# A change to a kernel

A Trainium2 kernel in raw Bass for eight cores. Each change is traced through the code before it is run; then its result is given, and at the end why.

## The inputs

From the reference program:

~~~python
kernel_name = 'mk_perceiver_d1_seqx_r2_bfb7d6'
~~~

The reference program's inputs, by name, type and shape, before any split over the cores:

~~~text
x: float32 [16, 64, 512]
ctx_768: float32 [16, 512, 384]
L0_xattn_Wq: float32 [512, 512]
L0_xattn_bq: float32 [512]
L0_xattn_Wk: float32 [384, 512]
L0_xattn_bk: float32 [512]
L0_xattn_Wv: float32 [384, 512]
L0_xattn_bv: float32 [512]
L0_xattn_Wo: float32 [512, 512]
L0_xattn_bo: float32 [512]
L0_attn_w_qkv: float32 [512, 3072]
L0_attn_w_out: float32 [1024, 512]
L0_attn_b_out: float32 [512]
L0_attn_ln_gamma: float32 [512]
L0_attn_ln_beta: float32 [512]
L0_ffn_W_fc: float32 [2048, 512]
L0_ffn_b_fc: float32 [2048]
L0_ffn_A_fc: float32 [16, 512]
L0_ffn_B_fc: float32 [2048, 16]
L0_ffn_W_proj: float32 [512, 2048]
L0_ffn_b_proj: float32 [512]
L0_ffn_A_proj: float32 [16, 2048]
L0_ffn_B_proj: float32 [512, 16]
~~~

## The kernel

This version passes the check below. Parts that the changes do not touch are left out, as marked.

~~~python
from contextlib import ExitStack
import numpy as np
import concourse.bass as bass
from concourse import mybir
from concourse.alu_op_type import AluOpType as ALU
ACT = mybir.ActivationFunctionType
F32 = mybir.dt.float32
F32R = mybir.dt.float32r
I32 = mybir.dt.int32
X, XY = mybir.AxisListType.X, mybir.AxisListType.XY
MAX = bass.bass_isa.ReduceOp.max
CORES = 8
P = 128
DMA = 16
BANK = 512
SBUF_FROM, SBUF_TO = 16512, 229144
B, Q, S, D, C = 2, 64, 512, 512, 384
TOK = B * Q
DC, CC, SC = D // P, C // P, S // P
HEADS, LHEADS, DH = 16, 32, 32
PAIRS = HEADS // 2
INNER = LHEADS * DH
G = INNER // P
F = 2048
FT = F // P
R = 16
LR = 32
SCALE = DH ** -0.5
CLAMP = 10000.0
REST = 1792
RESTS = 14
RING = 6
BY_VECTOR = (0, 6, 10)
VW = DH + 1
BY_SCALAR = 10
NANS = B * PAIRS + RESTS - len(BY_VECTOR)
QMAX = 127.0
MAGIC = 1.5 * 2.0 ** 23
LORA = 2.0
NORM_EPS = (1e-5, 1e-5, 1e-6, 1e-5)
PIECES = (4, 5, 0, 1, 2, 3)
class Arena:
    def __init__(self, nc, at, to):
        self.nc, self.at, self.to = nc, at, to
    def place(self, name, shape, dtype=F32):
        size = 4 * int(np.prod(shape[1:]))
        t = self.nc.alloc_sbuf_tensor_at(name, shape, dtype, offset=self.at)
        self.last = self.at
        self.at += -(-size // 32) * 32
        assert self.at <= self.to, (name, self.at, self.to)
        return t
    def over(self, name, shape, dtype):
        return self.nc.alloc_sbuf_tensor_at(name, shape, dtype, offset=self.last)
def perceiver(nc, a, out):
    with ExitStack() as st:
        def sem(name):
            return st.enter_context(nc.semaphore(name))
        pairs = [st.enter_context(nc.psum_tensor(f"banks{i}", [P, 2, BANK], F32)) for i in range(4)]
# ... lines 59 to 97 left out
        bfc_raw = act_of.over("bfc_raw", [3 * LR, F], F32)
        h_high, h_low = act_of.place("h_high", [P, FT, TOK], F32R), act_of.place("h_low", [P, FT, TOK], F32R)
        aT = act_of.place("aT", [P, DC, 2 * R], F32R)
        b_fc, b_pj = act_of.place("b_fc", [3 * LR, F], F32R), act_of.place("b_pj", [3 * LR, D], F32R)
# ... lines 102 to 104 left out
        bpj_raw = act_of.over("bpj_raw", [3 * LR, D], F32)
# ... lines 106 to 135 left out
        qkT = latent.place("qkT", [P, 2 * G, TOK])
        lvals = [latent.place(f"lvals{b}", [P, LHEADS // 2, 2, DH]) for b in range(B)]
        lprobs = latent.place("lprobs", [P, G, 4, Q])
        lprobsT = latent.place("lprobsT", [P, LHEADS // 2, TOK])
# ... lines 140 to 142 left out
        U, S_ps, T_ps, O_ps = ([pair[:, i, :] for i in range(2)] for pair in pairs)
        lscore_banks = (pairs[0], pairs[3])
# ... lines 145 to 156 left out
        half_seen, moments_ready, eps_added, rstd_ready, xn_ready, xn_turned, xnT_ready = sem("half_seen"), sem("moments_ready"), sem("eps_added"), sem("rstd_ready"), sem("xn_ready"), sem("xn_turned"), sem("xnT_ready")
# ... lines 158 to 162 left out
        nan_step, nan_summed = sem("nan_step"), sem("nan_summed")
        uniform_summed, uniform_copied, uniform_turned, uniform_ready, outs_turned, at_biased, at_ready = (sem(n) for n in ("uniform_summed", "uniform_copied", "uniform_turned", "uniform_ready", "outs_turned", "at_biased", "at_ready"))
        y_ready, x_biased, x_ready, beta_added = sem("y_ready"), sem("x_biased"), sem("x_ready"), sem("beta_added")
        piece_ready, piece_copied, lvals_zeroed, lvals_ready = sem("piece_ready"), sem("piece_copied"), sem("lvals_zeroed"), sem("lvals_ready")
        lscores_ready, lmax_ready, shifted, lexp_done = (sem(n) for n in ("lscores_ready", "lmax_ready", "shifted", "lexp_done"))
        lsum_step, lnormed, lturned, lturned_copied, lpv_ready, louts_ready = (sem(n) for n in ("lsum_step", "lnormed", "lturned", "lturned_copied", "lpv_ready", "louts_ready"))
        bout_split, y2_ready, y2_step = sem("bout_split"), sem("y2_ready"), sem("y2_step")
        part_seen, wmax_ready, allmax_ready, scale_step = sem("part_seen"), sem("wmax_ready"), sem("allmax_ready"), sem("scale_step")
        fc_rounded, fc_ready, pj_rounded, pj_ready = sem("fc_rounded"), sem("fc_ready"), sem("pj_rounded"), sem("pj_ready")
        a_high, a_low, b_high, b_low = (sem(n) for n in ("a_high", "a_low", "b_high", "b_low"))
        u_ready, u_step, u_packed, u_summed = (sem(n) for n in ("u_ready", "u_step", "u_packed", "u_summed"))
        xT_is_high, xT_is_low = sem("xT_is_high"), sem("xT_is_low")
        h_ready, gelu_done, h_turned, h_is_high, h_is_low = (sem(n) for n in ("h_ready", "gelu_done", "h_turned", "h_is_high", "h_is_low"))
# ... lines 176 to 178 left out
        UNITS = [(kind, b, u) for b in range(B) for kind in ("keys", "values") for u in range(DC)]
        BESIDE = {0: [6], 1: [7], **{n: [n + 6] for n in range(2, 10)}}
        SEEN_BESIDE_BY_ACT = {1: (2,), 2: (3,), 3: (4,), 4: (5,), 6: (8,), 7: (9,), 8: (12,), 9: (13,)}
        SEEN_BESIDE_BY_DVE = {0: 0, 6: 6, 8: 10}
        WK_PARTS = slice(0, P), slice(P, 2 * P), slice(2 * P, D)
        def own(e):
            return slice(64 * e, 64 * e + 64)
        def unit_bank(w):
            return (U + S_ps)[w] if w < DC else U[w % 2]
        def used_up(w):
            kind, b, u = UNITS[w]
            return (k_low, 2 * (4 * b + u + 1)) if kind == "keys" else (v_ready, 4 * b + u + 1)
        def seen(i):
            pairs_before = sum(i >= v for v in BY_VECTOR)
            if any(i in (v, v + 1) for v in BY_VECTOR):
                return seen_by_dve, pairs_before
            return seen_by_act, i + 1 - 2 * pairs_before
        def turned_copied(n):
            return (copied_by_dve, n + 1) if n < BY_SCALAR else (copied_by_act, n + 1 - BY_SCALAR)
        def output_half(i):
            return slice((1 - i) * D // 2, (2 - i) * D // 2)
        def by_chunk(ap):
            return ap.rearrange("p (c n) -> p c n", c=4)
        def turned_norm(half):
            return norm_banks[half][:, 0:2 * P].rearrange("p (c n) -> p c n", c=2)
        def latent_values(k, b, e):
            to = lvals[b][64 * e:64 * e + 64, 8 * k:8 * k + 8, e, :]
            return to, S_ps[k][64 * b:64 * b + 64, :].rearrange("p (j e d) -> p j e d", j=8, e=2)[:, :, e, :]
        def octet(o):
            return lprobs[:, 4 * (o // 2):4 * (o // 2) + 4, 2 * (o % 2):2 * (o % 2) + 2, :]
        def queries(r):
            return qT[32 * r:32 * r + 32].rearrange("p c (b q) -> p c b q", b=B)
        def high_queries(r, at_rows):
            by_half = q_high[32 * at_rows:32 * at_rows + 32].rearrange("p (c i) b n -> p c i b n", i=2)
            return by_half[:, :, r // 2, :, (r % 2) * Q:(r % 2 + 1) * Q]
        @block.sync
        def _(sp):
            sp.dma_start(wk_raw[:, :, WK_PARTS[0]], a["wk"][:, :, WK_PARTS[0]]).then_inc(wk_loaded[0], DMA)
            for c in range(CC):
                sp.dma_start(ctx_raw[0][:, c, :], a["ctx"][:, 0, c, :]).then_inc(ctx0_loaded[c], DMA)
            for i in (1, 2):
                sp.dma_start(wk_raw[:, :, WK_PARTS[i]], a["wk"][:, :, WK_PARTS[i]]).then_inc(wk_loaded[i], DMA)
            sp.dma_start(resid[:], a["x"]).then_inc(x_loaded, DMA)
            sp.dma_start(col_biases[:], a["col_biases"]).then_inc(cols_loaded, DMA)
            sp.dma_start(wv_raw[:], a["wv"]).then_inc(wv_loaded, DMA)
            sp.dma_start(wq[:], a["wq"]).then_inc(wq_loaded, DMA)
            sp.dma_start(ctx_raw[1][:], a["ctx"][:, 1]).then_inc(ctx1_loaded, DMA)
            for i in range(RESTS):
                if i >= RING:
                    sp.wait_ge(*seen(i - RING))
                sp.dma_start(rest[(i + 2) % RING][:], a["rest"][:, i * REST:(i + 1) * REST]).then_inc(rest_loaded[(i + 2) % RING], DMA)
                if i == 8:
                    sp.dma_start(wo[:], a["wo"]).then_inc(wo_loaded, DMA)
                    sp.dma_start(bo_rows[:], a["bo"].partition_broadcast(P)).then_inc(bo_loaded, DMA)
            for piece, last in zip(PIECES, (9, 9, 11, 12, 13, 13)):
                sp.wait_ge(*seen(last))
                if last > 10:
                    sp.wait_ge(*seen(11))
                sp.dma_start(wqkv[:, piece], a["wqkv"][:, piece]).then_inc(wqkv_loaded[piece], DMA)
            sp.wait_ge(q_ready, 1)
            sp.dma_start(bout_row[:], a["b_out"].unsqueeze(0)).then_inc(rows_loaded, DMA)
            for n, t in (("gamma", gamma_rows), ("beta", beta_rows), ("b_proj", bproj_rows)):
                sp.dma_start(t[:], a[n].partition_broadcast(P)).then_inc(rows_loaded, DMA)
            sp.dma_start(aT_raw[:], a["aT"]).then_inc(lora_loaded, DMA)
            sp.wait_ge(unit_ready, len(UNITS))
            for i in range(4):
                sp.dma_start(wfc_raw[:, i, :], a["wfc"][:, i, :]).then_inc(wfc_loaded[i], DMA)
            sp.wait_ge(scores_ready, B * PAIRS)
            for i in range(4):
                sp.dma_start(wpj_raw[:, 4 * i:4 * i + 4, 0:D], a["wpj"][:, 4 * i:4 * i + 4, :]).then_inc(wpj_loaded[i], DMA)
            sp.dma_start(wout[:], a["wout"]).then_inc(wout_loaded, DMA)
            sp.wait_ge(piece_ready, 6)
            sp.dma_start(bfc_raw[:], a["b_fc"]).then_inc(b_loaded, DMA)
            sp.dma_start(bpj_raw[:], a["b_pj"]).then_inc(b_loaded, DMA)
            for i in range(2):
                sp.wait_ge(o_ready, i + 1)
                cols = output_half(i)
                sp.dma_start(out[:, cols], o_rows[:, cols]).then_inc(stored, DMA)
            sp.wait_ge(stored, 2 * DMA)
        @block.gpsimd
        def _(pool):
            pool.memset(ident[:], 0.0).then_inc(ident_ready, 1)
            pool.wait_ge(ident_ready, 1)
            pool.affine_select(out=ident[:], in_=ident[:], compare_op=ALU.not_equal, fill=1.0, base=0,
                               pattern=[[-1, P]], channel_multiplier=1).then_inc(ident_ready, 1)
            pool.memset(q_high[:].bitcast(F32), 0.0).then_inc(consts_set, 1)
            pool.memset(q_low[:].bitcast(F32), 0.0).then_inc(consts_set, 1)
            pool.memset(power[:], -0.5).then_inc(consts_set, 1)
            pool.memset(lowest[:], -CLAMP).then_inc(consts_set, 1)
            for b in range(B):
                pool.memset(vals[b][:, :, :, DH:VW], 1.0).then_inc(consts_set, 1)
            pool.wait_ge(consts_set, 6)
            def invert_deviation(k):
                pool.wait_ge(eps_added, k + 1)
                pool.tensor_tensor(rstd[:], variance[:], power[:], ALU.pow).then_inc(rstd_ready, 1)
            invert_deviation(0)
            pool.wait_ge(bo_loaded, DMA)
            pool.wait_ge(xn_ready, 2)
            pool.tensor_tensor(resid[:], resid[:], bo_rows[:], ALU.add).then_inc(x_biased, 1)
            invert_deviation(1)
            pool.wait_ge(pv_ready, B * PAIRS)
            for b in range(B):
                pool.memset(lvals[b][:], 0.0).then_inc(lvals_zeroed, 1)
            pool.wait_ge(xn_ready, 4)
            pool.wait_ge(rows_loaded, 4 * DMA)
            pool.tensor_tensor(resid[:], resid[:], beta_rows[:], ALU.add).then_inc(beta_added, 1)
            def whole_max(w):
                pool.wait_ge(wmax_ready, w + 1)
                pool.partition_all_reduce(allmax[:, w:w + 1], wmax[:, w:w + 1], P, MAX).then_inc(allmax_ready, 1)
            whole_max(0)
            whole_max(1)
            def low_rows(t, raw, k):
                rows, cols = slice(2 * LR, 3 * LR), slice(k * BANK, (k + 1) * BANK)
                pool.tensor_tensor(t[rows, cols], raw[rows, cols], t[rows, cols].bitcast(F32), ALU.subtract).then_inc(b_low, 1)
            pool.wait_ge(allmax_ready, 2)
            for k in range(F // BANK):
                pool.wait_ge(b_high, k // 2 + 1)
                low_rows(b_fc, bfc_raw, k)
            pool.wait_ge(b_low, F // BANK)
            invert_deviation(2)
            invert_deviation(3)
            pool.wait_ge(xn_ready, 6)
            pool.tensor_tensor(resid[:], resid[:], bproj_rows[:], ALU.add).then_inc(beta_added, 1)
            pool.wait_ge(beta_added, 2)
            pool.wait_ge(b_high, 3)
            low_rows(b_pj, bpj_raw, 0)
        @block.scalar
        def _(act):
            def see_rest(i):
                k = seen(i)[1]
                act.wait_ge(rest_loaded[(i + 2) % RING], (i // RING + 1) * DMA)
                act.activation(rest[(i + 2) % RING][:], rest[(i + 2) % RING][:], ACT.Copy, scale=0.0,
                               accum_out=nansum[:, B * PAIRS + k - 1:B * PAIRS + k]).then_inc(seen_by_act, 1)
            def unit(w):
# ... lines 313 to 317 left out
                else:
                    act.copy(vals[b][:, u, :, 0:DH], unit_bank(w)[:].rearrange("p (h d) -> p h d", h=HEADS)).then_inc(v_ready, 1)
            def take_norm(k):
                for half in range(2):
                    act.wait_ge(xn_turned, 2 * k + half + 1)
                    act.copy(xnT[:, 2 * half:2 * half + 2, :], turned_norm(half)).then_inc(xnT_ready, 1)
            def exponentials(n):
                act.wait_ge(max_ready, n + 1)
                if n >= 2:
                    act.wait_ge(turned, n - 1)
                act.activation(bounds[n % 2][:], lowest[:], ACT.Exp, bias=negmax[n % 2][:])
                act.activation(probs[n % 2][:], S_ps[n % 2][:], ACT.Exp, bias=negmax[n % 2][:],
                               accum_out=nansum[:, n:n + 1]).then_inc(exp_done, 1)
            def high_keys_weights(part):
                act.wait_ge(wk_loaded[part], DMA)
                act.copy(wkh[:, :, WK_PARTS[part]], wk_raw[:, :, WK_PARTS[part]]).then_inc(wk_high, 1)
# ... lines 334 to 360 left out
            def copy_turned(n):
                act.wait_ge(turned, n + 1)
                act.wait_ge(pv_ready, n - 1)
                act.copy(probsT[n % 2][:], T_ps[n % 2][:]).then_inc(copied_by_act, 1)
            unit(5)
            for n in range(B * PAIRS):
# ... lines 367 to 375 left out
            act.wait_ge(y_ready, 2)
            act.copy(ones_row[:], ones[0:1, :]).then_inc(bout_split, 1)
            act.copy(bout_high[:], bout_row[:]).then_inc(bout_split, 1)
            take_norm(1)
            def piece(k):
                act.wait_ge(piece_ready, k + 1)
                i = (0, 2, 1, 3)[k]
                act.copy(qkT[:, 4 * i:4 * i + 4, :], by_chunk((S_ps + T_ps)[k][:])).then_inc(piece_copied, 1)
            def values(k):
                act.wait_ge(piece_ready, 5 + k)
                act.wait_ge(lvals_zeroed, B)
                for e in range(2):
                    to, bank = latent_values(k, 0, e)
                    act.copy(to, bank).then_inc(lvals_ready, 1)
            def lexp(o):
                act.wait_ge(shifted, o + 1)
                heads = octet(o).rearrange("p g r k -> p g (r k)")
                act.activation(heads, heads, ACT.Exp, scale=SCALE).then_inc(lexp_done, 1)
            def copy_lturned(o):
                act.wait_ge(lturned, o + 1)
                act.copy(lprobsT[:, 4 * o:4 * o + 4, :], by_chunk(T_ps[o % 2][:])).then_inc(lturned_copied, 1)
            def take_louts(half):
                act.wait_ge(lpv_ready, 2 * half + 2)
                act.copy(louts[:, 4 * half:4 * half + 4, :], by_chunk(S_ps[half][:])).then_inc(louts_ready, 1)
            def fc_round(i):
                act.activation(wfc_raw[:, i, :], wfc_raw[:, i, :], ACT.Copy, scale=winv[:, 0:1], bias=MAGIC).then_inc(fc_rounded, 1)
            def pj_round(i):
                act.activation(wpj_raw[:, 4 * i:4 * i + 4, 0:D], wpj_raw[:, 4 * i:4 * i + 4, 0:D], ACT.Copy, scale=winv[:, 1:2], bias=MAGIC).then_inc(pj_rounded, 1)
            piece(0)
            piece(1)
            act.wait_ge(scale_step, 3)
            piece(2)
            fc_round(0)
            lexp(0)
            piece(3)
            lexp(1)
            fc_round(1)
            fc_round(2)
            values(0)
# ... lines 415 to 420 left out
            act.wait_ge(lora_loaded, DMA)
            act.copy(aT[:, :, 0:R], aT_raw[:, 0:DC]).then_inc(a_high, 1)
            act.copy(wpj[:, :, D:D + R], aT_raw[:, DC:]).then_inc(a_high, 1)
            fc_round(3)
            copy_lturned(2)
            copy_lturned(3)
            act.wait_ge(b_loaded, 2 * DMA)
            act.copy(b_fc[:, 0:F // 2], bfc_raw[:, 0:F // 2]).then_inc(b_high, 1)
            take_louts(1)
            act.copy(b_fc[:, F // 2:F], bfc_raw[:, F // 2:F]).then_inc(b_high, 1)
            act.copy(b_pj[:], bpj_raw[:]).then_inc(b_high, 1)
            act.wait_ge(scale_step, 6)
            for i in range(3):
# ... lines 434 to 439 left out
            def gelu(k):
                act.wait_ge(h_ready, k + 1)
                act.activation(h_rows[:, k * BANK:(k + 1) * BANK], (U + S_ps)[k][:], ACT.Gelu, scale=hscale[:]).then_inc(gelu_done, 1)
            def high(k):
                act.wait_ge(h_turned, k + 1)
                act.copy(h_high[:, 4 * k:4 * k + 4, :], by_chunk((T_ps + U)[k][:])).then_inc(h_is_high, 1)
# ... lines 446 to 452 left out
        def _(dve):
            def half_statistics(src, half):
                dve.bn_stats(stats[:, half, :], src).then_inc(half_seen, 1)
            def moments_of_halves(k):
                dve.wait_ge(half_seen, 2 * k + 2)
                dve.bn_aggr(moments[:], stats[:]).then_inc(moments_ready, 1)
                dve.wait_ge(moments_ready, k + 1)
                dve.tensor_scalar(variance[:], moments[:, 1:2], NORM_EPS[k], None, ALU.add).then_inc(eps_added, 1)
            def statistics(k):
                for half in range(2):
                    half_statistics(resid[:, half * D // 2:(half + 1) * D // 2], half)
                moments_of_halves(k)
                dve.wait_ge(rstd_ready, k + 1)
            def normalise():
                for half in range(2):
                    cols = slice(half * D // 2, (half + 1) * D // 2)
                    dve.tensor_scalar(xn[:, cols], resid[:, cols], moments[:, 0:1], rstd[:], ALU.subtract, ALU.mult).then_inc(xn_ready, 1)
            def low(dst, raw, high, done):
                dve.tensor_tensor(dst, raw, high.bitcast(F32), ALU.subtract).then_inc(done, 1)
            def unit(w):
                kind, b, u = UNITS[w]
                if kind == "keys":
                    dve.wait_ge(k_high, 2 * (4 * b + u + 1))
                    for e in range(2):
                        dve.scalar_tensor_tensor(keys[b][own(1 - e), 2 * u + e, :], unit_bank(w)[own(e), :], bk[own(e), u:u + 1],
                                                 keys[b][own(e), 2 * u + e, :].bitcast(F32), ALU.add, ALU.subtract).then_inc(k_low, 1)
            def see_rest(i):
                first, second = rest[(i + 2) % RING], rest[(i + 3) % RING]
                k = seen(i)[1]
                for n in (i, i + 1):
                    dve.wait_ge(rest_loaded[(n + 2) % RING], (n // RING + 1) * DMA)
                at_k = NANS - len(BY_VECTOR) + k - 1
                dve.scalar_tensor_tensor(first[:], first[:], 0.0, second[:], ALU.mult, ALU.mult, accum_out=nansum[:, at_k:at_k + 1]).then_inc(seen_by_dve, 1)
            dve.memset(ones[:], 1.0).then_inc(ones_set, 1)
            def low_keys_weights(part):
                dve.wait_ge(wk_high, part + 1)
                low(wkl[:, :, WK_PARTS[part]], wk_raw[:, :, WK_PARTS[part]], wkh[:, :, WK_PARTS[part]], wk_low)
# ... lines 490 to 511 left out
            def maximum(n):
                dve.wait_ge(scores_ready, n + 1)
                dve.tensor_reduce(rawmax[n % 2][:], S_ps[n % 2][:], X, ALU.max, negate=True).then_inc(rawmax_ready, 1)
                dve.wait_ge(rawmax_ready, n + 1)
                if n >= 2:
                    dve.wait_ge(exp_done, n - 1)
                dve.tensor_scalar(negmax[n % 2][:], rawmax[n % 2][:], CLAMP, -CLAMP, ALU.min, ALU.max).then_inc(max_ready, 1)
            def clamp(n):
                dve.wait_ge(exp_done, n + 1)
                dve.tensor_scalar(probs[n % 2][:], probs[n % 2][:], 1.0, bounds[n % 2][:], ALU.min, ALU.max).then_inc(clamped, 1)
            def copy_turned(n):
                dve.wait_ge(turned, n + 1)
                if n >= 2:
                    dve.wait_ge(pv_ready, n - 1)
                dve.tensor_copy(probsT[n % 2][:], T_ps[n % 2][:]).then_inc(copied_by_dve, 1)
# ... lines 527 to 536 left out
            def bias_outputs(g):
                b, half = g // 2, g % 2
                chunks = slice(2 * half, 2 * half + 2)
                dve.wait_ge(outs_turned, g + 1)
                dve.tensor_tensor(at[:, chunks, b, :], U[b][:, half * P:(half + 1) * P].rearrange("p (k q) -> p k q", k=2),
                                  bv[:, chunks].unsqueeze(2).to_broadcast((P, 2, Q)), ALU.add).then_inc(at_biased, 1)
            def choose(chunks, batches):
                shape = (P, chunks.stop - chunks.start, batches.stop - batches.start, Q)
                dve.copy_predicated(at[:, chunks, batches], T_ps[0][:, 0:1].bitcast(I32).unsqueeze(1).unsqueeze(2).to_broadcast(shape),
                                    uniform[:, chunks, batches].unsqueeze(3).to_broadcast(shape)).then_inc(at_ready, 1)
            N = B * PAIRS
# ... lines 548 to 600 left out
            def lmaximum(o):
                dve.wait_ge(lscores_ready, o + 1)
                s = lscore_banks[o % 2].rearrange("p r (g k) -> p r g k", g=G)[:, :, 4 * (o // 2):4 * (o // 2) + 4, :]
                dve.tensor_reduce(rowmax[o % 2][:], s, X, ALU.max).then_inc(lmax_ready, 1)
                dve.wait_ge(lmax_ready, o + 1)
                dve.tensor_tensor(octet(o).rearrange("p g r k -> p r g k"), s, rowmax[o % 2][:].unsqueeze(3).to_broadcast((P, 2, 4, Q)), ALU.subtract).then_inc(shifted, 1)
            def lnormalise(o):
                dve.wait_ge(lexp_done, o + 1)
                dve.tensor_reduce(rowsum[o % 2][:], octet(o), X, ALU.add).then_inc(lsum_step, 1)
                dve.wait_ge(lsum_step, 2 * o + 1)
                dve.reciprocal(rowsum[o % 2][:], rowsum[o % 2][:]).then_inc(lsum_step, 1)
                dve.wait_ge(lsum_step, 2 * o + 2)
                dve.tensor_tensor(octet(o), octet(o), rowsum[o % 2][:].unsqueeze(3).to_broadcast((P, 4, 2, Q)), ALU.mult).then_inc(lnormed, 1)
            def values(k):
                dve.wait_ge(piece_ready, 5 + k)
                dve.wait_ge(lvals_zeroed, B)
                for e in range(2):
                    to, bank = latent_values(k, 1, e)
                    dve.tensor_copy(to, bank).then_inc(lvals_ready, 1)
            def part_max(w, i, raw, loaded, axes=X):
                dve.wait_ge(loaded, DMA)
                dve.tensor_reduce(absmax[:, w, i:i + 1], raw, axes, ALU.max, apply_absolute_value=True).then_inc(part_seen, 1)
            def fc_part(i):
                part_max(0, i, wfc_raw[:, i, :], wfc_loaded[i])
            def fc_whole(i):
                dve.wait_ge(fc_rounded, i + 1)
                dve.tensor_scalar(wfc[:, i, :], wfc_raw[:, i, :], MAGIC, None, ALU.subtract).then_inc(fc_ready, 1)
            def pj_whole(i):
                dve.wait_ge(pj_rounded, i + 1)
                dve.tensor_scalar(wpj[:, 4 * i:4 * i + 4, 0:D], wpj_raw[:, 4 * i:4 * i + 4, 0:D], MAGIC, None, ALU.subtract).then_inc(pj_ready, 1)
            def pj_part(i):
                part_max(1, i, wpj_raw[:, 4 * i:4 * i + 4, 0:D], wpj_loaded[i], XY)
            def whole_max(w):
                dve.wait_ge(part_seen, 4 * w + 4)
                dve.tensor_reduce(wmax[:, w:w + 1], absmax[:, w, :], X, ALU.max).then_inc(wmax_ready, 1)
            def scales(w):
                dve.wait_ge(allmax_ready, w + 1)
                dve.tensor_scalar(wscale[:, w:w + 1], allmax[:, w:w + 1], 1.0 / QMAX, None, ALU.mult).then_inc(scale_step, 1)
                dve.wait_ge(scale_step, 3 * w + 1)
                dve.reciprocal(winv[:, w:w + 1], wscale[:, w:w + 1]).then_inc(scale_step, 1)
                dve.wait_ge(scale_step, 3 * w + 2)
                dve.tensor_scalar(wtwice[:, w:w + 1], winv[:, w:w + 1], LORA, None, ALU.mult).then_inc(scale_step, 1)
            for i in range(4):
                fc_part(i)
            whole_max(0)
            pj_part(0)
            scales(0)
            pj_part(1)
            lmaximum(0)
            lmaximum(1)
            lnormalise(0)
            lnormalise(1)
            pj_part(2)
            values(0)
            lmaximum(2)
            lmaximum(3)
            lnormalise(2)
            lnormalise(3)
            values(1)
            pj_part(3)
            whole_max(1)
            for i in range(3):
                fc_whole(i)
            dve.wait_ge(a_high, 2)
            low(aT[:, :, R:2 * R], aT_raw[:, 0:DC], aT[:, :, 0:R], a_low)
            low(wpj[:, :, D + R:D + 2 * R], aT_raw[:, DC:], wpj[:, :, D:D + R], a_low)
            scales(1)
            fc_whole(3)
            for half in range(2):
                dve.wait_ge(y2_ready, half + 1)
                half_statistics(y2_banks[half][:, 0:D // 2], half)
            moments_of_halves(2)
            dve.wait_ge(rows_loaded, 4 * DMA)
            for half in range(2):
                cols = slice(half * D // 2, (half + 1) * D // 2)
                dve.scalar_tensor_tensor(y_rows[:, cols], y2_banks[half][:, 0:D // 2], moments[:, 0:1], gamma_rows[:, cols], ALU.subtract, ALU.mult).then_inc(y2_step, 1)
            dve.wait_ge(y2_step, 2)
            dve.wait_ge(rstd_ready, 3)
# ... lines 679 to 684 left out
            for half in range(2):
                cols = slice(half * D // 2, (half + 1) * D // 2)
                dve.tensor_scalar(xn[:, cols], resid[:, cols], moments[:, 0:1], None, ALU.subtract).then_inc(xn_ready, 1)
            for half in range(2):
                dve.wait_ge(xT_is_high, half + 1)
                low(xT_low[:, 2 * half:2 * half + 2, :], turned_norm(half), xT_high[:, 2 * half:2 * half + 2, :], xT_is_low)
            dve.wait_ge(rstd_ready, 4)
            dve.tensor_scalar(hscale[:], rstd[:], wscale[:, 0:1], None, ALU.mult).then_inc(hscale_ready, 1)
            dve.tensor_scalar(unscale[:], variance[:].to_broadcast((P, LR)), rstd[:], winv[:, 0:1], ALU.mult, ALU.mult).then_inc(unscale_ready, 1)
            def pack(w, u, bank):
                dve.wait_ge(u_ready, w + 1)
                dve.wait_ge(u_step, 3 * w + 1)
                dve.tensor_scalar(u_raw[0:R, :], bank[0:R, 0:TOK], wtwice[0:R, w:w + 1], None, ALU.mult).then_inc(u_step, 1)
                dve.wait_ge(u_step, 3 * w + 2)
                dve.tensor_copy(u[0:LR, :], u_raw[:]).then_inc(u_step, 1)
                dve.tensor_copy(u[2 * LR:3 * LR, :], u_raw[:]).then_inc(u_packed, 1)
                dve.wait_ge(u_step, 3 * w + 3)
                low(u[LR:2 * LR, :], u_raw[:], u[0:LR, :], u_packed)
            pj_whole(0)
            dve.wait_ge(unscale_turned, 1)
            dve.tensor_copy(u_raw[:], T_ps[1][0:LR, 0:TOK]).then_inc(u_step, 1)
            pack(0, u_fc, O_ps[0])
            for i in range(1, 4):
# ... lines 708 to 712 left out
            dve.wait_ge(u_packed, 2)
            dve.tensor_reduce(u_rows[:], O_ps[0][:, D // 2:D // 2 + 2 * R].rearrange("p (i r) -> p r i", i=2), X, ALU.add).then_inc(u_step, 1)
            dve.wait_ge(beta_added, 2)
            dve.wait_ge(b_low, F // BANK + 1)
            dve.scalar_tensor_tensor(o_rows[:, output_half(0)], O_ps[0][:, 0:D // 2], wscale[:, 1:2], resid[:, output_half(0)], ALU.mult, ALU.add).then_inc(half_out, 1)
            pack(1, u_pj, S_ps[0])
            dve.wait_ge(half_out, 1)
            for i in range(2):
                cols = output_half(i)
                dve.wait_ge(z_ready, i + 1)
                dve.scalar_tensor_tensor(o_rows[:, cols], (S_ps[1], O_ps[1])[i][:, 0:D // 2], wscale[:, 1:2], (o_rows, resid)[i][:, cols], ALU.mult, ALU.add).then_inc(o_ready, 1)
        @block.tensor
        def _(pe):
# ... lines 726 to 745 left out
            def turn_norm(k):
                for half in range(2):
                    pe.wait_ge(xn_ready, 2 * k + half + 1)
                    for c in range(2):
                        at_c = (2 * half + c) * P
                        mm = pe.transpose(norm_banks[half][:, c * P:(c + 1) * P], xn[:, at_c:at_c + P], ident[:])
                    mm.then_inc(xn_turned, 1)
            def keep_warm(times, bank=S_ps[1]):
                for _ in range(times):
                    pe.matmul(bank[:, 0:P], ones[:], ones[:], start=True, stop=True)
# ... lines 756 to 799 left out
            def turn_outputs(g):
                b, half = g // 2, g % 2
                pe.wait_ge(out_taken, 2 * (g + 1))
                pe.transpose(U[b][:, half * P:(half + 1) * P], outs[:, b, half * P:(half + 1) * P], ident[:]).then_inc(outs_turned, 1)
            def uniform_values(c):
                pe.wait_ge(mean_ready, 1)
                pe.wait_ge(*used_up(len(UNITS) - 2))
                mm = pe.matmul(U[0][0:B, :], ctxmean[:, c, :], wv_raw[:, c, :], start=(c == 0), stop=(c == CC - 1))
                if c == CC - 1:
                    mm.then_inc(uniform_summed, 1)
            def turn_uniform():
                pe.wait_ge(uniform_copied, 1)
                for k in range(DC):
                    mm = pe.transpose(U[0][:, DC * Q + k * B:DC * Q + (k + 1) * B], uniform_rows[:, k * P:(k + 1) * P], ident[0:B, 0:B])
                mm.then_inc(uniform_turned, 1)
            def project_attention(half, chunks):
                for k in chunks:
                    mm = pe.matmul(y_banks[half][:, 0:D // 2], at[:, k].rearrange("p b q -> p (b q)"), wo[:, k, half * D // 2:(half + 1) * D // 2], start=(k == 0), stop=(k == DC - 1))
                    if k == DC - 1:
                        mm.then_inc(y_ready, 1)
            N = B * PAIRS
# ... lines 821 to 843 left out
            pe.wait_ge(nan_step, 2)
            pe.matmul(T_ps[0][:, 0:1], ones[:], anynan[:], start=True, stop=True).then_inc(nan_summed, 1)
            weighted_values(N - 1)
            pe.wait_ge(wo_loaded, DMA)
# ... lines 848 to 854 left out
            keep_warm(12)
            turn_norm(1)
            keep_warm(2)
            def piece(k, beside=None):
                pe.wait_ge(wqkv_loaded[PIECES[k]], DMA)
                for m in range(4):
                    for c in range(DC):
                        if k == 0 and m == 0 and c % 2 == 0:
                            pe.wait_ge(xnT_ready, 2 + c // 2 + 1)
                        mm = pe.matmul((S_ps + T_ps)[k][:, m * P:(m + 1) * P], wqkv[:, PIECES[k], c, m * P:(m + 1) * P], xnT[:, c, :], start=(c == 0), stop=(c == DC - 1))
                    if m == 3:
                        mm.then_inc(piece_ready, 1)
                    if beside is not None:
                        lscores(beside, m)
            def values(k, beside=None):
                pe.wait_ge(wqkv_loaded[PIECES[4 + k]], DMA)
                pe.wait_ge(piece_copied, k + 1)
                for c in range(DC):
                    mm = pe.matmul(S_ps[k][:], xnT[:, c, :], wqkv[:, PIECES[4 + k], c, :], start=(c == 0), stop=(c == DC - 1))
                    if c == DC - 1:
                        mm.then_inc(piece_ready, 1)
                    if beside is not None:
                        for quarter in ((), (0,), (1,), (2, 3))[c]:
                            lscores(beside, quarter)
            def lscores(half, quarter):
                pair = quarter // 2
                if quarter == 0:
                    pe.wait_ge(piece_copied, 2 * half + 2)
                    if half:
                        pe.wait_ge(shifted, 2)
                for g in range(4 * half + 2 * (quarter % 2), 4 * half + 2 * (quarter % 2) + 2):
                    for i in range(2):
                        rows = slice(32 * (2 * pair + i), 32 * (2 * pair + i) + 32)
                        for b in range(B):
                            toks = slice(b * Q, (b + 1) * Q)
                            mm = pe.matmul(lscore_banks[pair][64 * b:64 * b + 64, i, g * Q:(g + 1) * Q], qkT[rows, g, toks], qkT[rows, G + g, toks], start=True, stop=True)
                if quarter % 2:
                    mm.then_inc(lscores_ready, 1)
            def turn_lprobs(o):
                pe.wait_ge(lnormed, o + 1)
                if o >= 2:
                    pe.wait_ge(lturned_copied, o - 1)
                for i in range(4):
                    mm = pe.transpose(T_ps[o % 2][:, i * P:(i + 1) * P], octet(o)[:, i].rearrange("p r k -> p (r k)"), ident[:])
                mm.then_inc(lturned, 1)
            def lweighted(o):
                k = o // 2
                pe.wait_ge(lturned_copied, o + 1)
                pe.wait_ge(lvals_ready, 4 * k + 4)
                for i in range(4):
                    pair = (4 * (4 * k + i) + 2 * (o % 2)) // 2
                    for b in range(B):
                        dst = S_ps[k][64 * (o % 2):64 * (o % 2) + 64, i * TOK + b * Q:i * TOK + (b + 1) * Q]
                        mm = pe.matmul(dst, lvals[b][:, pair].rearrange("p e d -> p (e d)"), lprobsT[:, 4 * o + i, b * Q:(b + 1) * Q], start=True, stop=True)
                mm.then_inc(lpv_ready, 1)
            def project_latents(chunks, halves=(0, 1)):
                for half in halves:
                    cols = slice(half * D // 2, (half + 1) * D // 2)
                    for g in chunks:
                        if g == 0:
                            pe.wait_ge(shifted, 4)
                            pe.wait_ge(bout_split, 3)
                            pe.matmul(y2_banks[half][:, 0:D // 2], ones_row[:], bout_high[:, cols], start=True, stop=False)
                            pe.matmul(y2_banks[half][:, 0:D // 2], ones_row[:], bout_low[:, cols], start=False, stop=False)
                            pe.wait_ge(wout_loaded, DMA)
                        if g % 4 == 0:
                            pe.wait_ge(louts_ready, g // 4 + 1)
                        mm = pe.matmul(y2_banks[half][:, 0:D // 2], louts[:, g, :], wout[:, g, cols], start=False, stop=(g == G - 1))
                        if g == G - 1:
                            mm.then_inc(y2_ready, 1)
            piece(0)
            piece(1)
            piece(2)
            piece(3, beside=0)
            values(0, beside=1)
            turn_lprobs(0)
            turn_lprobs(1)
            values(1)
            lweighted(0)
            lweighted(1)
            project_latents(range(0, 2))
            turn_lprobs(2)
            turn_lprobs(3)
            project_latents(range(2, 3))
            lweighted(2)
            lweighted(3)
            project_latents(range(3, 8))
            keep_warm(14)
            turn_norm(2)
# ... lines 944 to 951 left out
            def add_lora(k):
                if k == 0:
                    pe.wait_ge(u_packed, 2)
                pe.wait_ge(b_low, k + 1)
                pe.matmul((U + S_ps)[k][:], u_fc[:], b_fc[:, k * BANK:(k + 1) * BANK], start=False, stop=True).then_inc(h_ready, 1)
            def turn_hidden(k):
                pe.wait_ge(gelu_done, k + 1)
                for i in range(4):
                    f = 4 * k + i
                    mm = pe.transpose((T_ps + U)[k][:, i * P:(i + 1) * P], h_rows[:, f * P:(f + 1) * P], ident[:])
                mm.then_inc(h_turned, 1)
            def project(k, half, chunks=range(4)):
                cols = slice(D // 2, D + 2 * R) if half == 0 else slice(0, D // 2)
                pe.wait_ge(pj_ready, k + 1)
                pe.wait_ge(h_is_low, k + 1)
                for f in (4 * k + i for i in chunks):
                    for n, part in enumerate((h_high, h_low)):
                        mm = pe.matmul(O_ps[half][:, 0:cols.stop - cols.start], part[:, f, :], wpj[:, f, cols], start=(f == 0 and n == 0), stop=(half == 0 and f == FT - 1 and n == 1))
                if half == 0 and f == FT - 1:
                    mm.then_inc(u_summed, 1)
            def output_lora(half):
                bank = (S_ps[1], O_ps[1])[half]
                pe.matmul(bank[:, 0:D // 2], u_pj[:], b_pj[:, output_half(half)], start=(half == 0), stop=True).then_inc(z_ready, 1)
            hidden(0)
            pe.wait_ge(unscale_ready, 1)
            pe.transpose(T_ps[1][0:LR, 0:TOK], unscale[:], ident[:]).then_inc(unscale_turned, 1)
            pe.wait_ge(a_low, 2)
            parts = [(aT[:, c, 0:R], x[:, c, :]) for x in (xT_high, xT_low) for c in range(DC)] + [(aT[:, c, R:2 * R], xT_high[:, c, :]) for c in range(DC)]
            for n, (low_rank, x) in enumerate(parts):
# ... lines 981 to 999 left out
            pe.wait_ge(u_step, 4)
            pe.transpose(S_ps[0][0:R, 0:TOK], u_rows[:], ident[:]).then_inc(u_ready, 1)
            project(2, 1)
            project(3, 1, range(2))
            pe.wait_ge(u_packed, 4)
            pe.wait_ge(b_low, F // BANK + 1)
            output_lora(0)
            project(3, 1, range(2, 4))
            output_lora(1)
SHAPES = {
# ... lines 1010 to 1014 left out
def chunks(w):
    return np.ascontiguousarray(w.reshape(-1, P, w.shape[1]).transpose(1, 0, 2))
def by_pair_group(v):
    return v.reshape(2, 4, 2, DH, *v.shape[1:]).swapaxes(1, 2).reshape(v.shape)
def pieces(w):
    blocks = w.reshape(DC, P, 6, BANK).transpose(1, 2, 0, 3)
    placed = np.empty_like(blocks)
    placed[:, list(PIECES)] = blocks[:, [0, 2, 1, 3, 4, 5]]
    return np.ascontiguousarray(placed)
def three_times(rows):
    padded = np.zeros((3, LR, rows.shape[1]), rows.dtype)
    padded[:, :len(rows)] = rows
    return padded.reshape(3 * LR, -1)
def columns(v):
    return v.reshape(DC, P).T
def kernel(x, ctx_768, L0_xattn_Wq, L0_xattn_bq, L0_xattn_Wk, L0_xattn_bk, L0_xattn_Wv, L0_xattn_bv, L0_xattn_Wo, L0_xattn_bo,
# ... lines 1031 to 1059 left out
    args = {name: nc.dram_tensor(f"{name}_dram", shape, F32, kind="ExternalInput").ap() for name, shape in SHAPES.items()}
    out = nc.dram_tensor("out_dram", (P, D), F32, kind="ExternalOutput").ap()
# ... lines 1062 to 1065 left out
~~~

## The check

Each version is built for the chip and then run in the instruction-level simulator with its race detector on. The run must end, and the outputs must be finite and agree with the reference within bounds. A version can fail by a data race, a semaphore race, a deadlock, NaN or inf, wrong values, a read of memory that it has not written, or a refusal by the build. The simulator fills memory that was never written with NaN and refuses most reads of bytes that still belong to an earlier tile.

## Change 1, to the kernel above

~~~diff
--- before.py
+++ after.py
@@ -163,13 +163,13 @@
         nan_step, nan_summed = sem("nan_step"), sem("nan_summed")
         uniform_summed, uniform_copied, uniform_turned, uniform_ready, outs_turned, at_biased, at_ready = (sem(n) for n in ("uniform_summed", "uniform_copied", "uniform_turned", "uniform_ready", "outs_turned", "at_biased", "at_ready"))
         y_ready, x_biased, x_ready, beta_added = sem("y_ready"), sem("x_biased"), sem("x_ready"), sem("beta_added")
-        piece_ready, piece_copied, lvals_zeroed, lvals_ready = sem("piece_ready"), sem("piece_copied"), sem("lvals_zeroed"), sem("lvals_ready")
+        piece_ready, piece_copied, lvals_zeroed, lvals_by_act, lvals_by_dve = (sem(n) for n in ("piece_ready", "piece_copied", "lvals_zeroed", "lvals_by_act", "lvals_by_dve"))
         lscores_ready, lmax_ready, shifted, lexp_done = (sem(n) for n in ("lscores_ready", "lmax_ready", "shifted", "lexp_done"))
         lsum_step, lnormed, lturned, lturned_copied, lpv_ready, louts_ready = (sem(n) for n in ("lsum_step", "lnormed", "lturned", "lturned_copied", "lpv_ready", "louts_ready"))
         bout_split, y2_ready, y2_step = sem("bout_split"), sem("y2_ready"), sem("y2_step")
         part_seen, wmax_ready, allmax_ready, scale_step = sem("part_seen"), sem("wmax_ready"), sem("allmax_ready"), sem("scale_step")
         fc_rounded, fc_ready, pj_rounded, pj_ready = sem("fc_rounded"), sem("fc_ready"), sem("pj_rounded"), sem("pj_ready")
-        a_high, a_low, b_high, b_low = (sem(n) for n in ("a_high", "a_low", "b_high", "b_low"))
+        a_high, a_low, b_high, bfc_low, bpj_low = (sem(n) for n in ("a_high", "a_low", "b_high", "bfc_low", "bpj_low"))
         u_ready, u_step, u_packed, u_summed = (sem(n) for n in ("u_ready", "u_step", "u_packed", "u_summed"))
         xT_is_high, xT_is_low = sem("xT_is_high"), sem("xT_is_low")
         h_ready, gelu_done, h_turned, h_is_high, h_is_low = (sem(n) for n in ("h_ready", "gelu_done", "h_turned", "h_is_high", "h_is_low"))
@@ -276,10 +276,10 @@
             pool.wait_ge(xn_ready, 2)
             pool.tensor_tensor(resid[:], resid[:], bo_rows[:], ALU.add).then_inc(x_biased, 1)
             invert_deviation(1)
+            pool.wait_ge(xn_ready, 4)
             pool.wait_ge(pv_ready, B * PAIRS)
             for b in range(B):
                 pool.memset(lvals[b][:], 0.0).then_inc(lvals_zeroed, 1)
-            pool.wait_ge(xn_ready, 4)
             pool.wait_ge(rows_loaded, 4 * DMA)
             pool.tensor_tensor(resid[:], resid[:], beta_rows[:], ALU.add).then_inc(beta_added, 1)
             def whole_max(w):
@@ -287,21 +287,14 @@
                 pool.partition_all_reduce(allmax[:, w:w + 1], wmax[:, w:w + 1], P, MAX).then_inc(allmax_ready, 1)
             whole_max(0)
             whole_max(1)
-            def low_rows(t, raw, k):
-                rows, cols = slice(2 * LR, 3 * LR), slice(k * BANK, (k + 1) * BANK)
-                pool.tensor_tensor(t[rows, cols], raw[rows, cols], t[rows, cols].bitcast(F32), ALU.subtract).then_inc(b_low, 1)
-            pool.wait_ge(allmax_ready, 2)
-            for k in range(F // BANK):
-                pool.wait_ge(b_high, k // 2 + 1)
-                low_rows(b_fc, bfc_raw, k)
-            pool.wait_ge(b_low, F // BANK)
             invert_deviation(2)
             invert_deviation(3)
             pool.wait_ge(xn_ready, 6)
             pool.tensor_tensor(resid[:], resid[:], bproj_rows[:], ALU.add).then_inc(beta_added, 1)
             pool.wait_ge(beta_added, 2)
             pool.wait_ge(b_high, 3)
-            low_rows(b_pj, bpj_raw, 0)
+            rows = slice(2 * LR, 3 * LR)
+            pool.tensor_tensor(b_pj[rows], bpj_raw[rows], b_pj[rows].bitcast(F32), ALU.subtract).then_inc(bpj_low, 1)
         @block.scalar
         def _(act):
             def see_rest(i):
@@ -386,7 +379,7 @@
                 act.wait_ge(lvals_zeroed, B)
                 for e in range(2):
                     to, bank = latent_values(k, 0, e)
-                    act.copy(to, bank).then_inc(lvals_ready, 1)
+                    act.copy(to, bank).then_inc(lvals_by_act, 1)
             def lexp(o):
                 act.wait_ge(shifted, o + 1)
                 heads = octet(o).rearrange("p g r k -> p g (r k)")
@@ -395,7 +388,7 @@
                 act.wait_ge(lturned, o + 1)
                 act.copy(lprobsT[:, 4 * o:4 * o + 4, :], by_chunk(T_ps[o % 2][:])).then_inc(lturned_copied, 1)
             def take_louts(half):
-                act.wait_ge(lpv_ready, 2 * half + 2)
+                act.wait_ge(lpv_ready, half + 1)
                 act.copy(louts[:, 4 * half:4 * half + 4, :], by_chunk(S_ps[half][:])).then_inc(louts_ready, 1)
             def fc_round(i):
                 act.activation(wfc_raw[:, i, :], wfc_raw[:, i, :], ACT.Copy, scale=winv[:, 0:1], bias=MAGIC).then_inc(fc_rounded, 1)
@@ -403,12 +396,12 @@
                 act.activation(wpj_raw[:, 4 * i:4 * i + 4, 0:D], wpj_raw[:, 4 * i:4 * i + 4, 0:D], ACT.Copy, scale=winv[:, 1:2], bias=MAGIC).then_inc(pj_rounded, 1)
             piece(0)
             piece(1)
+            piece(2)
+            lexp(0)
+            lexp(1)
             act.wait_ge(scale_step, 3)
-            piece(2)
             fc_round(0)
-            lexp(0)
             piece(3)
-            lexp(1)
             fc_round(1)
             fc_round(2)
             values(0)
@@ -616,7 +609,7 @@
                 dve.wait_ge(lvals_zeroed, B)
                 for e in range(2):
                     to, bank = latent_values(k, 1, e)
-                    dve.tensor_copy(to, bank).then_inc(lvals_ready, 1)
+                    dve.tensor_copy(to, bank).then_inc(lvals_by_dve, 1)
             def part_max(w, i, raw, loaded, axes=X):
                 dve.wait_ge(loaded, DMA)
                 dve.tensor_reduce(absmax[:, w, i:i + 1], raw, axes, ALU.max, apply_absolute_value=True).then_inc(part_seen, 1)
@@ -640,24 +633,27 @@
                 dve.reciprocal(winv[:, w:w + 1], wscale[:, w:w + 1]).then_inc(scale_step, 1)
                 dve.wait_ge(scale_step, 3 * w + 2)
                 dve.tensor_scalar(wtwice[:, w:w + 1], winv[:, w:w + 1], LORA, None, ALU.mult).then_inc(scale_step, 1)
+            def low_rows(k):
+                dve.wait_ge(b_high, k + 1)
+                rows, cols = slice(2 * LR, 3 * LR), slice(k * F // 2, (k + 1) * F // 2)
+                low(b_fc[rows, cols], bfc_raw[rows, cols], b_fc[rows, cols], bfc_low)
             for i in range(4):
                 fc_part(i)
             whole_max(0)
-            pj_part(0)
-            scales(0)
-            pj_part(1)
             lmaximum(0)
             lmaximum(1)
+            scales(0)
             lnormalise(0)
             lnormalise(1)
-            pj_part(2)
-            values(0)
+            pj_part(0)
             lmaximum(2)
             lmaximum(3)
+            values(0)
             lnormalise(2)
             lnormalise(3)
             values(1)
-            pj_part(3)
+            for i in range(1, 4):
+                pj_part(i)
             whole_max(1)
             for i in range(3):
                 fc_whole(i)
@@ -667,6 +663,7 @@
             scales(1)
             fc_whole(3)
             for half in range(2):
+                low_rows(half)
                 dve.wait_ge(y2_ready, half + 1)
                 half_statistics(y2_banks[half][:, 0:D // 2], half)
             moments_of_halves(2)
@@ -713,7 +710,7 @@
             dve.wait_ge(u_packed, 2)
             dve.tensor_reduce(u_rows[:], O_ps[0][:, D // 2:D // 2 + 2 * R].rearrange("p (i r) -> p r i", i=2), X, ALU.add).then_inc(u_step, 1)
             dve.wait_ge(beta_added, 2)
-            dve.wait_ge(b_low, F // BANK + 1)
+            dve.wait_ge(bpj_low, 1)
             dve.scalar_tensor_tensor(o_rows[:, output_half(0)], O_ps[0][:, 0:D // 2], wscale[:, 1:2], resid[:, output_half(0)], ALU.mult, ALU.add).then_inc(half_out, 1)
             pack(1, u_pj, S_ps[0])
             dve.wait_ge(half_out, 1)
@@ -855,7 +852,7 @@
             keep_warm(12)
             turn_norm(1)
             keep_warm(2)
-            def piece(k, beside=None):
+            def piece(k):
                 pe.wait_ge(wqkv_loaded[PIECES[k]], DMA)
                 for m in range(4):
                     for c in range(DC):
@@ -864,8 +861,6 @@
                         mm = pe.matmul((S_ps + T_ps)[k][:, m * P:(m + 1) * P], wqkv[:, PIECES[k], c, m * P:(m + 1) * P], xnT[:, c, :], start=(c == 0), stop=(c == DC - 1))
                     if m == 3:
                         mm.then_inc(piece_ready, 1)
-                    if beside is not None:
-                        lscores(beside, m)
             def values(k, beside=None):
                 pe.wait_ge(wqkv_loaded[PIECES[4 + k]], DMA)
                 pe.wait_ge(piece_copied, k + 1)
@@ -873,22 +868,19 @@
                     mm = pe.matmul(S_ps[k][:], xnT[:, c, :], wqkv[:, PIECES[4 + k], c, :], start=(c == 0), stop=(c == DC - 1))
                     if c == DC - 1:
                         mm.then_inc(piece_ready, 1)
-                    if beside is not None:
-                        for quarter in ((), (0,), (1,), (2, 3))[c]:
-                            lscores(beside, quarter)
-            def lscores(half, quarter):
-                pair = quarter // 2
-                if quarter == 0:
-                    pe.wait_ge(piece_copied, 2 * half + 2)
-                    if half:
-                        pe.wait_ge(shifted, 2)
-                for g in range(4 * half + 2 * (quarter % 2), 4 * half + 2 * (quarter % 2) + 2):
-                    for i in range(2):
-                        rows = slice(32 * (2 * pair + i), 32 * (2 * pair + i) + 32)
-                        for b in range(B):
-                            toks = slice(b * Q, (b + 1) * Q)
-                            mm = pe.matmul(lscore_banks[pair][64 * b:64 * b + 64, i, g * Q:(g + 1) * Q], qkT[rows, g, toks], qkT[rows, G + g, toks], start=True, stop=True)
-                if quarter % 2:
+                    if beside is not None and c == 1:
+                        lscores(beside)
+            def lscores(half):
+                pe.wait_ge(piece_copied, 2 * half + 2)
+                if half:
+                    pe.wait_ge(shifted, 2)
+                for pair in range(2):
+                    for g in range(4 * half, 4 * half + 4):
+                        for i in range(2):
+                            rows = slice(32 * (2 * pair + i), 32 * (2 * pair + i) + 32)
+                            for b in range(B):
+                                toks = slice(b * Q, (b + 1) * Q)
+                                mm = pe.matmul(lscore_banks[pair][64 * b:64 * b + 64, i, g * Q:(g + 1) * Q], qkT[rows, g, toks], qkT[rows, G + g, toks], start=True, stop=True)
                     mm.then_inc(lscores_ready, 1)
             def turn_lprobs(o):
                 pe.wait_ge(lnormed, o + 1)
@@ -897,15 +889,16 @@
                 for i in range(4):
                     mm = pe.transpose(T_ps[o % 2][:, i * P:(i + 1) * P], octet(o)[:, i].rearrange("p r k -> p (r k)"), ident[:])
                 mm.then_inc(lturned, 1)
-            def lweighted(o):
-                k = o // 2
-                pe.wait_ge(lturned_copied, o + 1)
-                pe.wait_ge(lvals_ready, 4 * k + 4)
+            def lweighted(k):
+                pe.wait_ge(lturned_copied, 2 * k + 2)
+                pe.wait_ge(lvals_by_act, 2 * k + 2)
+                pe.wait_ge(lvals_by_dve, 2 * k + 2)
                 for i in range(4):
-                    pair = (4 * (4 * k + i) + 2 * (o % 2)) // 2
                     for b in range(B):
-                        dst = S_ps[k][64 * (o % 2):64 * (o % 2) + 64, i * TOK + b * Q:i * TOK + (b + 1) * Q]
-                        mm = pe.matmul(dst, lvals[b][:, pair].rearrange("p e d -> p (e d)"), lprobsT[:, 4 * o + i, b * Q:(b + 1) * Q], start=True, stop=True)
+                        for o in (2 * k, 2 * k + 1):
+                            pair = (4 * (4 * k + i) + 2 * (o % 2)) // 2
+                            dst = S_ps[k][64 * (o % 2):64 * (o % 2) + 64, i * TOK + b * Q:i * TOK + (b + 1) * Q]
+                            mm = pe.matmul(dst, lvals[b][:, pair].rearrange("p e d -> p (e d)"), lprobsT[:, 4 * o + i, b * Q:(b + 1) * Q], start=True, stop=True)
                 mm.then_inc(lpv_ready, 1)
             def project_latents(chunks, halves=(0, 1)):
                 for half in halves:
@@ -925,19 +918,18 @@
             piece(0)
             piece(1)
             piece(2)
-            piece(3, beside=0)
+            lscores(0)
+            piece(3)
             values(0, beside=1)
             turn_lprobs(0)
             turn_lprobs(1)
             values(1)
             lweighted(0)
-            lweighted(1)
             project_latents(range(0, 2))
             turn_lprobs(2)
             turn_lprobs(3)
             project_latents(range(2, 3))
-            lweighted(2)
-            lweighted(3)
+            lweighted(1)
             project_latents(range(3, 8))
             keep_warm(14)
             turn_norm(2)
@@ -952,7 +944,7 @@
             def add_lora(k):
                 if k == 0:
                     pe.wait_ge(u_packed, 2)
-                pe.wait_ge(b_low, k + 1)
+                pe.wait_ge(bfc_low, k // 2 + 1)
                 pe.matmul((U + S_ps)[k][:], u_fc[:], b_fc[:, k * BANK:(k + 1) * BANK], start=False, stop=True).then_inc(h_ready, 1)
             def turn_hidden(k):
                 pe.wait_ge(gelu_done, k + 1)
@@ -1002,7 +994,7 @@
             project(2, 1)
             project(3, 1, range(2))
             pe.wait_ge(u_packed, 4)
-            pe.wait_ge(b_low, F // BANK + 1)
+            pe.wait_ge(bpj_low, 1)
             output_lora(0)
             project(3, 1, range(2, 4))
             output_lora(1)
~~~

### Trace

1. The hunks, in order.
- Semaphores: `lvals_ready` becomes `lvals_by_act` and `lvals_by_dve`; `b_low` becomes `bfc_low` and `bpj_low`.
- Pool: `pool.wait_ge(xn_ready, 4)` moves ahead of the `lvals` memsets. The four `b_fc` low rows, with their waits `allmax_ready` 2, `b_high` k//2+1 and `b_low` 4, go away. The `b_pj` low rows stay and raise `bpj_low`.
- Scalar: `values` raises `lvals_by_act`. `take_louts` waits `lpv_ready` half+1. `piece(2)`, `lexp(0)` and `lexp(1)` come ahead of the `scale_step` 3 wait.
- Vector: `values` raises `lvals_by_dve`. A new `low_rows(k)` works on 1024-column halves. `lmaximum(0)`/`(1)` precede `scales(0)`, `values(0)` follows `lmaximum(3)`, and `pj_part(1..3)` come late. The `o_rows` write waits `bpj_low` 1.
- Tensor: `piece` loses `beside`. `lscores(half)` is one block, called before `piece(3)` and at c == 1 of `values(0)`. `lweighted(k)` covers two octets. `add_lora` waits `bfc_low` k//2+1, and `output_lora(0)` waits `bpj_low` 1.

2. Split semaphores. Each new one has a single raising engine: Scalar, Vector, Vector, Pool. `values(k)` raises by 2 per engine, so after k = 0 each count is 2 and after k = 1 it is 4. `lweighted(k)` waits for 2k+2 on both, that is 2 then 4. The old wait on one count of 4k+4 mixed two engines; the new pair cannot be met by the wrong engine. Scalar's `values(1)` call lies in lines left out. `bfc_low` reaches 2, and `add_lora` asks for 1, 1, 2, 2. `bpj_low` reaches 1 and is waited at 1. The counts agree.

3. Pool. Does the earlier `xn_ready` 4 wait close a cycle? Its producer is the second normalisation on Vector, which needs `rstd_ready` 2, raised by `invert_deviation(1)` just above. `lvals_zeroed` is needed only by `values`, much later. No cycle. The removed `allmax_ready` 2 wait left Pool going to `invert_deviation(2)`, which waits `eps_added` 3. Vector raises that after `scales(1)`, which waited `allmax_ready` 2, so the reduction is complete anyway. The removed `b_low` 4 was a self-wait for work now on Vector. `b_pj[rows]` has all 512 columns, the old BANK slice exactly, and it still follows `b_high` 3.

4. Can Scalar, Vector and Tensor lock at the start of the latent part?
- Tensor: `piece(0)` to `piece(2)`, then `lscores(0)` waits `piece_copied` 2, from Scalar's first two pieces, which wait for nothing new.
- Scalar: `piece(2)` waits `piece_ready` 3, raised before `lscores(0)`; `lexp(0)` and `lexp(1)` wait `shifted` 1 and 2.
- Vector: after `whole_max(0)` it runs `lmaximum(0)` and `(1)`, waiting `lscores_ready` 1 and 2, then `scales(0)` on `allmax_ready` 1.
- Pool's reduction needs `wmax_ready` 1, already raised, plus earlier loads.
Scalar then gets `scale_step` 3, runs `fc_round(0)` and copies piece 3 at `piece_ready` 4. The chain runs out cleanly.

5. `lscores` indices. Half 0 uses g = 0..3; pair 0 writes U, pair 1 the O banks; one increment closes each pair, so the counts are 1, 2, then 3, 4 for half 1. `lmaximum(o)` reads `lscore_banks[o % 2]` at group 4*(o//2), which matches counts 1 to 4. Pieces 0 and 1 land in `qkT` 0:4 and 8:12, exactly the rows g and G+g of half 0. Half 1 waits `piece_copied` 4 and `shifted` 2.
Row tiles: the row group is 32*(2*pair+i), and the bank is i of that pair, so no two row groups share a bank. The Trainium skill's PSUM page warns of collisions between different row tiles in one bank; each row tile here has its own. The halves b sit on partitions 0:64 and 64:128.

6. Does `lscores(1)` inside `values(0)` disturb the open sum in `S_ps[0]`? It writes only U and O banks. The zero region of a `start=True` matmul is its own bank, so c = 2, 3 still add. While pair 1 is written, `lmaximum(2)` reads U only. Earlier users of U and O before `lscores(0)`: the `piece_copied` 2 wait is unchanged and follows `take_norm(1)` on Scalar, and the only added early start is the omission of `wqkv_loaded` for piece 3, which protects weights, not banks.

7. T banks. `turn_lprobs(0)` overwrites `T_ps[0]`, last read by Scalar's `piece(2)`. Tensor already waited `piece_copied` 4 in `lscores(1)`, which covers both T banks.

8. Early writes. `piece(2)` writes `qkT` 4:8 and `lmaximum(0)` writes `lprobs` without first having `scale_step` 3 or `allmax_ready` 1. Could old data under them still be in use? The arena starts are left out. `piece_ready` 3 implies `xnT_ready` 4, hence `xn_ready` 4 and everything Vector did before it. What the lost waits gave beyond that includes Pool's `lvals` memset, its read of `beta_rows`, and the reduction. `lvals` is placed beside `qkT` and `lprobs` in the same arena by successive `place` calls, so it is disjoint. `beta_rows` cannot be placed from the printed lines, so a small doubt stays.

9. `lweighted(0)`: i = 0, b = 0 gives o = 0 to partitions 0:64 and o = 1 to 64:128, columns 0:64; the last is i = 3, b = 1, o = 1. Every matmul is `start=True, stop=True`, so no sum is cut. All use the full 128 rows, so there are only column tiles. It waits `lturned_copied` 2. Before, `take_louts(0)` needed `lpv_ready` 2, thus `lturned_copied` 2 as well, so any order of the left-out Scalar lines that ran before still runs. The last matmul carries the increment, and matmuls complete in order, so `lpv_ready` half+1 means the whole bank.

10. Later Vector order. `lmaximum(2)`/`(3)` need only `lscores_ready` 4, which needs Scalar's `piece(3)` and nothing of Vector's `values(0)`. `values(0)` still comes before `lnormalise(2)`, whose `lexp_done` 3 comes from unseen lines. Moving `lmaximum` earlier only releases `lexp(2)` sooner. `part_seen` reaches 4, then 8 before `whole_max(1)`. `scales(1)` then follows Pool's second reduction.

11. `low_rows`. k = 0: rows 64:96, columns 0:1024, after `b_high` 1; k = 1: columns 1024:2048, after `b_high` 2. Scalar raises these after copying the same halves, and `b_loaded` was waited there. Operands are SBUF, both inputs start at partition 64, and the output matches its second input exactly.
Deadlock? `b_high` 1 needs `lturned` 4, hence `lnormed` 4, earlier on Vector. `b_high` 2 needs `lpv_ready` 2, hence `lvals_by_dve` 4, from `values(1)`, also earlier. `fc_round(3)` stands before both and needs only `scale_step` 3.
`bfc_raw` shares space with a buffer left out. If that is `h_rows`, `gelu(k)` follows `h_ready`, hence `bfc_low` k//2+1, covering those columns.

12. Weighing. No cycle, miscount, illegal operand or unordered access appears on the printed lines. The riskiest new access is Vector's in-place rewrite of `b_fc`, read by the LoRA matmul; `pe.wait_ge(bfc_low, k // 2 + 1)` with `dve.wait_ge(b_high, k + 1)` closes it. The remaining doubt is what lies under `lprobs` and `qkT` 4:8. The forecast is a pass.

Verdict before the run: it passes the check (chance of passing: 86 in 100).

### Result

The version passed the check. It also gave the right result on a Trainium2 chip.

## Why change 1 passed

A near version failed with a semaphore race:

~~~text
SemaphoreRace: Activation (I-489) increments semaphore 193:lvals_ready from 4 to 5 and is not ordered after PE (I-1667)'s wait for it >= 4, which can be met by DVE (I-860) (incremented it to 3), DVE (I-861) (incremented it to 4) and also by DVE (I-860) (incremented it to 3) and this update: on hardware the wait may pass after either.
~~~

From that version to this one:

~~~diff
--- before.py
+++ after.py
@@ -164,5 +164,5 @@
         uniform_summed, uniform_copied, uniform_turned, uniform_ready, outs_turned, at_biased, at_ready = (sem(n) for n in ("uniform_summed", "uniform_copied", "uniform_turned", "uniform_ready", "outs_turned", "at_biased", "at_ready"))
         y_ready, x_biased, x_ready, beta_added = sem("y_ready"), sem("x_biased"), sem("x_ready"), sem("beta_added")
-        piece_ready, piece_copied, lvals_zeroed, lvals_ready = sem("piece_ready"), sem("piece_copied"), sem("lvals_zeroed"), sem("lvals_ready")
+        piece_ready, piece_copied, lvals_zeroed, lvals_by_act, lvals_by_dve = (sem(n) for n in ("piece_ready", "piece_copied", "lvals_zeroed", "lvals_by_act", "lvals_by_dve"))
         lscores_ready, lmax_ready, shifted, lexp_done = (sem(n) for n in ("lscores_ready", "lmax_ready", "shifted", "lexp_done"))
         lsum_step, lnormed, lturned, lturned_copied, lpv_ready, louts_ready = (sem(n) for n in ("lsum_step", "lnormed", "lturned", "lturned_copied", "lpv_ready", "louts_ready"))
@@ -380,5 +380,5 @@
                 for e in range(2):
                     to, bank = latent_values(k, 0, e)
-                    act.copy(to, bank).then_inc(lvals_ready, 1)
+                    act.copy(to, bank).then_inc(lvals_by_act, 1)
             def lexp(o):
                 act.wait_ge(shifted, o + 1)
@@ -610,5 +610,5 @@
                 for e in range(2):
                     to, bank = latent_values(k, 1, e)
-                    dve.tensor_copy(to, bank).then_inc(lvals_ready, 1)
+                    dve.tensor_copy(to, bank).then_inc(lvals_by_dve, 1)
             def part_max(w, i, raw, loaded, axes=X):
                 dve.wait_ge(loaded, DMA)
@@ -892,5 +892,6 @@
             def lweighted(k):
                 pe.wait_ge(lturned_copied, 2 * k + 2)
-                pe.wait_ge(lvals_ready, 4 * k + 4)
+                pe.wait_ge(lvals_by_act, 2 * k + 2)
+                pe.wait_ge(lvals_by_dve, 2 * k + 2)
                 for i in range(4):
                     for b in range(B):
~~~

The weakest place is the hand-over of `lvals` to `lweighted(0)`. Scalar and Vector each make two copies in each `values(k)`. With one `lvals_ready`, Tensor's wait for 4 means "both finished `values(0)`" only if Scalar's third increment cannot come before Vector's second.

The near version has exactly that. Activation I-489 takes `lvals_ready` from 4 to 5, but PE I-1667's wait for 4 can be met by DVE I-860 and DVE I-861, or by I-860 and I-489. `lweighted(0)` could then read `lvals[1]` before Vector's second copy.

Scalar's `values(1)` itself waits only for `piece_ready` 6, which Tensor raises before it reaches that wait, and for `lvals_zeroed` 2, which `values(0)` has already awaited.

Likely protection in the kernel before the change: Vector ran `values(0)` before `lmaximum(2)`, so `shifted` 3, which `lexp(2)` awaits, came after both Vector increments. Where Scalar runs `lexp(2)` and `values(1)` is left out. The change puts `values(0)` after `lmaximum(3)`.

The passing version waits on `pe.wait_ge(lvals_by_act, 2 * k + 2)` and `pe.wait_ge(lvals_by_dve, 2 * k + 2)`. Each count has one raising engine, so 2 can only be its own first two copies. The rule, that different increments must not be able to meet one wait, comes from the message.

The trace in hindsight. The forecast was right. Step 2 decided it: "the new pair cannot be met by the wrong engine", with counts 2 then 4.

Step 10 is false in "only releases `lexp(2)` sooner": moving `lmaximum(2)` and `lmaximum(3)` ahead of `values(0)` also means `shifted` 3 and 4 no longer follow Vector's two `lvals` increments, which is likely why one shared count stopped being safe. The split makes that harmless, and step 12 names `b_fc` as the riskiest access instead.

The pass settles, for the checker, step 8's doubt about bytes under `lprobs` and `qkT` 4:8, and the chip gave the right result. Steps 8, 9, 10 and 11 leaned in part on left-out lines.

To carry over. When a reordering moves one engine's copies past the step that another engine's later copies wait for, recheck every semaphore both engines raise: ask whether the faster engine's next increment could complete the count, and look for one semaphore per raising engine.
